# A change to a kernel

A Trainium2 kernel in raw Bass. Each change is traced through the code before it is run; then its result is given, and at the end why.

## The inputs

The reference program's inputs, by name, type and shape:

~~~text
x: float32 [64, 64, 128]
ctx_1024: float32 [64, 64, 128]
g_xattn: float32 [1]
g_ffn: float32 [1]
L0_xattn_ln1_g: float32 [128]
L0_xattn_ln1_b: float32 [128]
L0_xattn_ln2_g: float32 [128]
L0_xattn_ln2_b: float32 [128]
L0_xattn_Wq: float32 [128, 128]
L0_xattn_Wk: float32 [128, 128]
L0_xattn_Wv: float32 [128, 128]
L0_xattn_Wfc: float32 [128, 128]
L0_ffn_Wg: float32 [128, 8]
L0_ffn_Ws1: float32 [128, 256]
L0_ffn_Ws3: float32 [128, 256]
L0_ffn_Ws2: float32 [256, 128]
L0_ffn_We1: float32 [8, 128, 256]
L0_ffn_We3: float32 [8, 128, 256]
L0_ffn_We2: float32 [8, 256, 128]
~~~

## The kernel

This version passes the check below. Parts that the changes do not touch are left out, as marked.

~~~python
from contextlib import ExitStack
import concourse.bass as bass
from concourse import mybir
ALU = mybir.AluOpType
ACT = mybir.ActivationFunctionType
AX_X = mybir.AxisListType.X
F32 = mybir.dt.float32
F32R = mybir.dt.float32r
I32 = mybir.dt.int32
P = 128
EPS = 1e-5
def gated_attention_and_experts(nc, x, ctx_in, g_xattn, g_ffn, ln1_g, ln1_b, ln2_g, ln2_b,
                                wq, wk, wv, wfc, wg, ws1, ws3, ws2, we1, we3, we2, out, w_dram):
    B, L, D = x.shape
    E, _, F = we1.shape
    HEADS = 16
    HD = D // HEADS
    SCALE = float(HD) ** -0.5
    NT = B * L // P
    HG = HEADS // 4
    CG = HG * HD
    NE = E + 1
    FH = F // P
    CH = 4
    NC = NT // CH
    CT = CH * P
    UP = 2 * F
    EW = UP + FH * D
    WALL = NE * EW
    WSL = 2 * P
    SPLITS = WALL // WSL
    WS_FROM = 4
    CLEARED_FIRST = 9
    T = B * L
    ROWS = CT
    HALF = ROWS // 2
    FULLS = 12
    HALVES = 7
    DYN = FULLS + HALVES
    SLOTS = E + DYN
    JMAX = T // ROWS
    STARTS = 2 * E + 1
    HIGHEST = E - 1
    TS = T + HALF
    XROWS = E * TS + ROWS
    XW = D + 2
    NOWHERE = 1000.0
    LARGEST = 1e38
    ZROWS = 8
    YROWS = 2 * T + SLOTS * ROWS
    XALL = -(-XROWS // (P * ZROWS)) * P * ZROWS
    WBUF = 5
    OWN = 3
    XT = 3
    YBUF = 4
    RING = 6
    XBUF = 4
    SHARED = NC
    BEFORE = SHARED - 2
    LB = 4
    MVS = 4 * LB
    UNITS = SHARED + SLOTS
    GROUPS = [(0, 8), (8, 16), (16, 24), (24, 32)]
    NG = len(GROUPS)
    QW = 4 * HD
    QT = D // QW
    NHP = HEADS // 2
    assert B % 2 == 0 and L == 64 and D == P and WALL % WSL == 0 and T % ROWS == 0 and NT == 32
# ... lines 69 to 72 left out
    xs = nc.dram_tensor("expert_rows", (XALL, XW), F32).ap()
    ys = nc.dram_tensor("token_sums", (YROWS, D), F32).ap()
    with ExitStack() as stack:
        def sb(name, shape, dt=F32):
            return stack.enter_context(nc.sbuf_tensor(name, shape, dt))
        def sem(name):
            return stack.enter_context(nc.semaphore(name))
        x_sb = sb("x_sb", [P, NT, D])
        c_sb = sb("c_sb", [P, NT, XW])
# ... lines 82 to 84 left out
        xT_hi = sb("xT_hi", [P, NC, CT], F32R)
        xT_lo = sb("xT_lo", [P, NC, CT], F32R)
# ... lines 87 to 133 left out
        GT = max(z - a for a, z in GROUPS)
# ... lines 135 to 138 left out
        carry = sb("carry", [P, NG + 1, E])
        pos = sb("pos", [P, 2, NT], I32)
        ones = sb("ones", [P, P])
# ... lines 142 to 144 left out
        more_than = sb("more_than", [P, 2, E, JMAX])
# ... lines 146 to 158 left out
        key_step = sb("key_step", [P, STARTS])
        place_at = sb("place_at", [P, DYN])
        slot_e = sb("slot_e", [P, DYN])
        slot_late = sb("slot_late", [P, DYN])
        slot_at = sb("slot_at", [P, DYN])
        slot_w = sb("slot_w", [P, DYN], I32)
        slot_row = sb("slot_row", [P, DYN], I32)
# ... lines 166 to 177 left out
        got2 = xT_lo[:, :, :].bitcast(F32).rearrange("p c (k d) -> p (c k) d", d=D)
        h_hi = sb("h_hi", [P, 2 * FH, CT], F32R)
        h_lo = sb("h_lo", [P, 2 * FH, CT], F32R)
        x_spare = {low: (xT_lo if low else xT_hi)[:, XT:BEFORE, :].rearrange("p c t -> p (c t)") for low in (False, True)}
        def by_tile(v):
            return v.rearrange("p (t e) -> p t e", e=E)
        ps = stack.enter_context(nc.psum_tensor("ps", [P, 8, 512], F32))
# ... lines 185 to 197 left out
        p_totals = ps[:, 7, 2 * D + 64:2 * D + 64 + E]
# ... lines 199 to 250 left out
        g_ready = sem("g_ready")
# ... lines 252 to 254 left out
        y_ready = sem("y_ready")
# ... lines 256 to 260 left out
        counted = sem("counted")
        ranked = sem("ranked")
        pos_ready = sem("pos_ready")
        totals_ready = sem("totals_ready")
        slots_ready = sem("slots_ready")
        scattered = sem("scattered")
        wbuf_in = [sem(f"wbuf{i}_in") for i in range(WBUF)]
        xrows_in = [sem(f"xrows{i}_in") for i in range(XBUF)]
        rows_turned = sem("rows_turned")
        rows_hi = sem("rows_hi")
# ... lines 271 to 284 left out
        FIRST, LAST = -3, NT + 5
        def attention_steps(step, first):
            for t in range(FIRST, LAST + 1):
                step(t, t % 2)
                if t == NT:
                    first()
        def expert_units(unit):
            for n in range(UNITS):
                unit(n)
        def within(i):
            return not isinstance(i, int) or 0 <= i < NT
        def reused(i, n=2):
            return not isinstance(i, int) or i >= n
        def up_bank(q, which):
            return 2 * (1 - q % 2) + which
        def slot_of(n):
            return n - BEFORE if BEFORE <= n < BEFORE + SLOTS else None
        def chunk_of(n):
            return n if n < BEFORE else n - SLOTS
        def expert_of(s):
            return s if s < HIGHEST else HIGHEST if s == SLOTS - 1 else None
        def found_of(s):
            return s - HIGHEST if HIGHEST <= s < SLOTS - 1 else None
        def groups_of(s):
            d = found_of(s)
            return CH if d is not None and d < FULLS else CH // 2
        def columns(n):
            s = slot_of(n)
            return CT if s is None else groups_of(s) * P
        def pieces(n):
            return columns(n) * FH // CT
        FIRST_PIECE = [0]
        for n in range(UNITS):
            FIRST_PIECE.append(FIRST_PIECE[n] + pieces(n))
        UNIT_OF = [n for n in range(UNITS) for _ in range(pieces(n))]
        def pieces_of(n):
            return range(FIRST_PIECE[n], FIRST_PIECE[n + 1])
        def lead(n):
            return 0 if n < 0 else UNIT_OF[min(FIRST_PIECE[n + 1] + 1, len(UNIT_OF) - 1)]
        def raised_in(n):
            return range(lead(n - 1) + 1, lead(n) + 1)
        def in_piece(n, f):
            return slice(0, CT) if pieces(n) == FH else slice(f * HALF, (f + 1) * HALF)
        def piece_of(n, f):
            return FIRST_PIECE[n] + min(f, pieces(n) - 1)
        def stores(s):
            return 16 * sum(groups_of(r) for r in range(s % YBUF, s, YBUF))
        def all_stores(m, but=0):
            return 16 * sum(groups_of(r) for r in range(m, SLOTS - but, YBUF))
        def yrows(s):
            return (yrows_a if s % YBUF < 2 else yrows_b)[:, s % 2, 0:groups_of(s) * P]
        def wbuf(b, low):
            if b < OWN:
                return (wbuf_lo if low else wbuf_hi)[:, b, :]
            return x_spare[low][:, (b - OWN) * EW:(b - OWN + 1) * EW]
        def w_of(n, low):
            s = slot_of(n)
            if s is not None and found_of(s) is not None:
                return wbuf(found_of(s) % WBUF, low)
            e = E if s is None else expert_of(s)
            return (w_lo if low else w_hi)[:, e * EW:(e + 1) * EW]
        def w_up(n, low, which, f):
            at = which * F + f * P
            return w_of(n, low)[:, at:at + P]
        def w_down(n, low, f):
            at = UP + f * D
            return w_of(n, low)[:, at:at + D]
        def x_chunk(n):
            return chunk_of(n) if slot_of(n) is None else slot_of(n) % XT
        def xT_tile(t, i):
            flat = t[:, :, :].rearrange("p c t -> p (c t)")
            return flat[:, i * P:(i + 1) * P] if isinstance(i, int) else flat[:, bass.ts(i, P)]
        def splits(t):
            return range(max(2 * (t - WS_FROM), 0), min(2 * (t - WS_FROM) + 2, SPLITS))
        def w_slice(j):
            return slice(j * WSL, (j + 1) * WSL)
        GATE_STEP = [14, 22, 30, None]
        COUNT_STEP = [16, 24, 32, None]
        RANK_STEP = [17, 25, 33, None]
        TAIL_UNIT = 0
        TURN_FROM = 1
        def turned_in(n):
            if n < BEFORE - 1:
                return []
            later = [u for u in raised_in(n + 1) if slot_of(u) is not None] if n + 1 < UNITS else []
            return list(raised_in(n)) + later if n == BEFORE - 1 else later
        def scatter_tiles(t):
            if 18 <= t < NT:
                return range(t - 18, t - 17)
            return {NT: [14], NT + 1: [15], NT + 2: [16], NT + 3: [17], NT + 4: [18], NT + 5: [19]}.get(t, [])
        def x2_bank(t):
            return p_x2 if t <= NT else p_x2_turn if t == NT + 1 else p_x2_late
        IN_FROM = [0, 4, 8, 20]
        def stats_tiles(t):
            if t < 2:
                return {-2: [4, 5], -1: [6, 7], 0: [8, 9], 1: [10, 11]}.get(t, [])
            return [t + 10] if t + 10 < NT else []
        @block.sync
        def _(sp):
            for k, (i0, i1) in enumerate(zip(IN_FROM, IN_FROM[1:] + [NT])):
                sp.dma_start(c_sb[:, i0:i1, 0:D], ct[:, i0:i1, :]).then_inc(c_in[k], 16)
                sp.dma_start(x_sb[:, i0:i1, :], xt[:, i0:i1, :]).then_inc(x_in[k], 16)
                if k == 0:
                    sp.wait_ge(small_in, 16 * 7)
                    sp.wait_ge(w_in, 64)
            blocks = xs.rearrange("(n p r) d -> n p (r d)", p=P, r=ZROWS)
            def load_slice(j):
                if j >= RING:
                    sp.wait_ge(w_split, j - RING + 1)
                e, part = divmod(j, 3)
                if part < 2:
                    src = ((we1, we3)[part][e] if e < E else (ws1, ws3)[part])
                    to = w_raw[:, j % RING, :]
                else:
                    src = (we2[e] if e < E else ws2).rearrange("(h f) d -> f h d", f=P)
                    to = w_raw[:, j % RING, :].rearrange("p (h d) -> p h d", h=FH)
                sp.dma_start(to, src).then_inc(w_slice_in[j % RING], 16)
            def clear_rows(n):
                sp.dma_start(blocks[n], zeros[:, :]).then_inc(rows_zero, 16)
            for j in range(SPLITS):
                load_slice(j)
                if j == RING - 1:
                    sp.wait_ge(zeros_set, 2)
                    for n in range(CLEARED_FIRST):
                        clear_rows(n)
# ... lines 410 to 413 left out
            def load_rows(s):
                e, d = expert_of(s), found_of(s)
                at = e * TS if d is None else sp.value_load(slot_row[0:1, d:d + 1], min_val=0, max_val=XROWS - ROWS)
                if s >= XBUF:
                    sp.wait_ge(rows_lo, s - XBUF + 1)
                k = groups_of(s)
                rows = xs[at:at + k * P, :] if d is None else xs[bass.ds(at, k * P), :]
                sp.dma_start(xrows[:, s % XBUF, 0:k, :].rearrange("p k d -> p (k d)"),
                             rows.rearrange("(p r) d -> p (r d)", p=P)).then_inc(xrows_in[s % XBUF], 16)
            def load_weights(d):
                b = d % WBUF
                e = sp.value_load(slot_w[0:1, d:d + 1], min_val=0, max_val=(E - 1) * EW)
                if d >= WBUF:
                    sp.wait_ge(y_ready, BEFORE + HIGHEST + d - WBUF + 1)
                elif d >= OWN:
                    sp.wait_ge(g_ready, FIRST_PIECE[BEFORE])
                for low, of in ((False, w_hi), (True, w_lo)):
                    sp.dma_start(wbuf(b, low).bitcast(F32), of[:, bass.ds(e, EW)].bitcast(F32)).then_inc(wbuf_in[b], 16)
            sp.wait_ge(w_split, SPLITS)
            sp.wait_ge(slots_ready, 1)
            for d in range(OWN):
                load_weights(d)
            sp.wait_ge(scattered, 16 * 2 * NT)
            for s in range(XBUF + 2):
                load_rows(s)
            for d in range(OWN, WBUF):
                load_weights(d)
# ... lines 441 to 444 left out
                    load_weights(found_of(s) + WBUF)
            def load_sums(to, at, landed):
                for c in range(NC):
                    sp.dma_start(to[:, c * CH:(c + 1) * CH, :].rearrange("p t d -> p (t d)"),
                                 ys[at + c * CT:at + (c + 1) * CT, :].rearrange("(p r) d -> p (r d)", p=P)).then_inc(
                                     landed[c], 16)
            sp.wait_ge(rows_lo, SLOTS)
            for m in range(YBUF):
                sp.wait_ge(ys_stored[m], all_stores(m, 1))
            load_sums(got1, 0, got_lower)
            sp.wait_ge(y_ready, UNITS)
            for m in range(YBUF):
                sp.wait_ge(ys_stored[m], all_stores(m))
            load_sums(got2, T, got_higher)
            for c in range(NC):
                o = slice(c * CH, (c + 1) * CH)
                sp.wait_ge(result_ready, c + 1)
                sp.dma_start(ot[:, o, :], x_sb[:, o, :]).then_inc(out_done, 16)
            sp.wait_ge(out_done, 16 * NC)
        @block.gpsimd
        def _(pool):
# ... lines 466 to 476 left out
            pool.wait_ge(mask_step, 3)
            pool.tensor_tensor(head_ab[:, 0:2, :], head_ab[:, 0:2, :], head_ab[:, 2:4, :], ALU.add).then_inc(mask_step, 1)
            pool.wait_ge(mask_step, 4)
            pool.tensor_tensor(head_mask[:, :], head_ab[:, 0, :], head_ab[:, 1, :], ALU.add).then_inc(mask_ready, 1)
            pool.wait_ge(mask_ready, 1)
            pool.iota(order[:, :], [[-1, E]], base=E, channel_multiplier=0,
                      allow_small_or_imprecise_dtypes=True).then_inc(consts_ready, 1)
            pool.memset(minus_half[:, :, :], -0.5)
            pool.memset(eps[:, :, :], EPS).then_inc(scale_step, 1)
            pool.wait_ge(scale_step, 1)
            def tables(part):
# ... lines 488 to 494 left out
                if part == 1:
# ... lines 496 to 504 left out
                    pool.iota(carry[:, 0, :], [[TS // P, E]], base=0, channel_multiplier=0,
                              allow_small_or_imprecise_dtypes=True).then_inc(table_step, 1)
                if part == 2:
                    pool.wait_ge(table_step, 2)
# ... lines 509 to 527 left out
            def scatter(i):
                pool.wait_ge(pos_ready, 1 + [i < z for _, z in GROUPS].index(True))
                if i == 0:
                    pool.wait_ge(rows_zero, 16 * (XALL // (P * ZROWS)))
                for k in range(2):
                    pool.indirect_dma_start(out=xs, out_offset=bass.IndirectOffsetOnAxis(pos[:, k, i:i + 1], 0),
                                            in_=c_sb[:, i, :], in_offset=None).then_inc(scattered, 16)
            def scale_first(k, part):
                o = slice(k * LB % MVS, k * LB % MVS + LB)
                one = scale_in[:, o, 1]
                at = k * SC + 1
                if part == 0:
                    pool.wait_ge(aggr_done, (k + 1) * LB)
                    if k > 0:
                        pool.wait_ge(scale_ready, k)
                    pool.tensor_tensor(var_eps[:, :, :], mv[:, o, :, 1], eps[:, :, :], ALU.add).then_inc(scale_step, 1)
                    pool.wait_ge(scale_step, at + 1)
                    pool.tensor_tensor(one, var_eps[:, :, 1], minus_half[:, :, 1], ALU.pow).then_inc(scale_step, 1)
                if part == 1:
                    pool.wait_ge(scale_step, at + 2)
                    pool.tensor_tensor(var_x[:, :], mv[:, o, 1, 1], one, ALU.mult).then_inc(scale_step, 1)
                    pool.wait_ge(scale_step, at + 3)
                    pool.tensor_tensor(var_x[:, :], var_x[:, :], one, ALU.mult).then_inc(scale_step, 1)
                    pool.wait_ge(scale_step, at + 4)
                    pool.tensor_tensor(var_x[:, :], var_x[:, :], eps[:, :, 0], ALU.add).then_inc(scale_step, 1)
                if part == 2:
                    pool.wait_ge(scale_step, at + 5)
                    pool.tensor_tensor(rstd_b[:, :], var_x[:, :], minus_half[:, :, 0], ALU.pow).then_inc(scale_step, 1)
                    pool.wait_ge(scale_step, at + 6)
                    pool.tensor_tensor(one, rstd_b[:, :], one, ALU.mult).then_inc(scale_step, 1)
                if part == 3:
                    pool.wait_ge(scale_step, at + 7)
                    pool.tensor_tensor(scale_in[:, o, 0], var_eps[:, :, 0], minus_half[:, :, 0],
                                       ALU.pow).then_inc(scale_ready, 1)
            SC = 7
            def step(t, b):
                m = 1 - b
                i = t + 1
# ... lines 566 to 601 left out
            def scatter_sums(n):
                s = slot_of(n)
                pool.wait_ge(y_taken, n + 1)
                for k in range(groups_of(s)):
                    pool.indirect_dma_start(out=ys, out_offset=bass.IndirectOffsetOnAxis(y_at[:, s, k:k + 1], 0),
                                            in_=yrows(s)[:, k * D:(k + 1) * D], in_offset=None).then_inc(
                                                ys_stored[s % YBUF], 16)
            def unit(n):
                if n == TAIL_UNIT:
                    for i in range(20, 24):
                        scatter(i)
                if n == TAIL_UNIT + 1:
                    for i in range(24, 32):
                        scatter(i)
                if n >= TURN_FROM and slot_of(n - 1) is not None:
                    scatter_sums(n - 1)
# ... lines 618 to 622 left out
        def _(act):
# ... lines 624 to 632 left out
            def gate_exponentials(g):
                t0, t1 = GROUPS[g]
                if g > 0:
                    act.wait_ge(pos_ready, g)
                act.wait_ge(logits_ready, t1)
                act.activation(by_tile(gate_tmp[:, 0, 0:(t1 - t0) * E]), p_logit[:, t0:t1, :], ACT.Exp,
                               scale=-1.0).then_inc(gate_exp, 1)
# ... lines 640 to 701 left out
            def silu(n):
                for q in pieces_of(n):
                    act.wait_ge(g_ready, q + 1)
                    if q >= 2:
                        act.wait_ge(h_done, q - 1)
                    else:
                        act.wait_ge(o_ready, NT)
                    act.activation(act_g[:, q % 2, :], ps[:, up_bank(q, 0), :], ACT.Silu).then_inc(silu_done, 1)
            def high(n):
                for q in pieces_of(n):
                    act.wait_ge(h_done, q + 1)
                    if q >= 4:
                        act.wait_ge(y_ready, UNIT_OF[q - 4] + 1)
                    act.activation(h_hi[:, q % 4, :], h[:, q % 2, :], ACT.Copy).then_inc(h_hi_done, 1)
            def high_rows(n):
                act.wait_ge(rows_turned, slot_of(n) + 1)
                act.wait_ge(g_ready, FIRST_PIECE[(x_chunk(n) if slot_of(n) < XT else n - XT) + 1])
                w = columns(n)
                act.activation(xT_hi[:, x_chunk(n), 0:w], ps[:, 7, 0:w], ACT.Copy).then_inc(rows_hi, 1)
            def take_sums(n):
                act.wait_ge(y_ready, n + 1)
                if n >= 2:
                    act.wait_ge(y_turned, n - 1)
                w = columns(n)
                act.activation(yT[:, n % 2, 0:w], ps[:, 4 + n % 2, 0:w], ACT.Copy).then_inc(yT_ready, 1)
            def first():
                silu(0)
                high(0)
            def unit(n):
                if n == TAIL_UNIT:
                    gate_exponentials(NG - 1)
                turned, raised = turned_in(n), raised_in(n)
                if n == BEFORE - 1:
                    take_sums(n)
                for slot in turned:
                    high_rows(slot)
                for one in raised:
                    silu(one)
                for one in raised:
                    high(one)
                if n != BEFORE - 1:
                    take_sums(n)
            def scale_sums():
                for c in range(NC):
                    act.wait_ge(got_lower[c], 16)
                    if c == 0:
                        act.wait_ge(shares_ready, 1)
                    for i in range(c * CH, (c + 1) * CH):
                        last = act.activation(got1[:, i, :], got1[:, i, :], ACT.Copy, scale=top1[:, i:i + 1])
                    last.then_inc(scaled, 1)
# ... lines 752 to 755 left out
        def _(dve):
# ... lines 757 to 763 left out
            def then(instruction):
                count[0] += 1
                instruction.then_inc(route, 1)
                dve.wait_ge(route, count[0])
            def routing(g, part):
# ... lines 769 to 773 left out
                def spread(v):
                    return v.unsqueeze(2).broadcast_to(full)
                def turned(v):
                    return v[:, 0:E * m].rearrange("p (e t) -> p t e", e=E)
                def pick(scores, top, which, picked):
                    then(dve.tensor_tensor(key, scores, spread(top), ALU.is_equal))
                    then(dve.tensor_tensor(key, key, late, ALU.mult))
                    then(dve.tensor_reduce(which, key, AX_X, ALU.max))
                    then(dve.tensor_tensor(picked, key, spread(which), ALU.is_equal))
# ... lines 783 to 807 left out
            def places(g):
                t0, t1 = GROUPS[g]
                tiles, m = slice(t0, t1), t1 - t0
                both = [P, 2, m, E]
                picks = gate_tmp[:, 2:4, 0:m * E].rearrange("p k (t e) -> p k t e", e=E)
                at = gate_tmp[:, 0:2, 0:m * E].rearrange("p k (t e) -> p k t e", e=E)
                dve.wait_ge(ranked, g + 1)
                then(dve.tensor_tensor(at, p_rank[:, 0:E * m].rearrange("p (e t) -> p t e", e=E).unsqueeze(1)
                                       .broadcast_to(both), picks, ALU.mult))
                then(dve.tensor_reduce(place_of[:, :, 0:m], at, AX_X, ALU.add))
                dve.tensor_copy(pos[:, :, tiles], place_of[:, :, 0:m]).then_inc(pos_ready, 1)
            def shares(part):
                if part == 0:
                    dve.reciprocal(top1[:, :], top1[:, :])
                    then(dve.reciprocal(top2[:, :], top2[:, :]))
                    then(dve.tensor_tensor(share[:, :], top1[:, :], top2[:, :], ALU.add))
                if part == 1:
                    then(dve.reciprocal(share[:, :], share[:, :]))
                    then(dve.tensor_scalar(share[:, :], share[:, :], gate3[:, 0:1], None, ALU.mult))
                    then(dve.tensor_tensor(top1[:, :], top1[:, :], share[:, :], ALU.mult))
                if part == 2:
                    dve.tensor_tensor(lower_first[:, :], first_pick[:, :], rank[:, :], ALU.is_gt)
                    then(dve.tensor_tensor(lower_second[:, :], rank[:, :], first_pick[:, :], ALU.is_gt))
                    then(dve.tensor_tensor(top2[:, :], top2[:, :], share[:, :], ALU.mult))
                if part == 3:
                    dve.tensor_tensor(share_tmp[:, 0, :], top1[:, :], lower_first[:, :], ALU.mult)
                    dve.tensor_tensor(share_tmp[:, 1, :], top2[:, :], lower_second[:, :], ALU.mult)
                    dve.tensor_tensor(share_tmp[:, 2, :], top1[:, :], lower_second[:, :], ALU.mult)
                    then(dve.tensor_tensor(share_tmp[:, 3, :], top2[:, :], lower_first[:, :], ALU.mult))
                if part == 4:
                    dve.tensor_tensor(top1[:, :], share_tmp[:, 0, :], share_tmp[:, 1, :], ALU.add)
                    dve.tensor_tensor(top2[:, :], share_tmp[:, 2, :], share_tmp[:, 3, :], ALU.add).then_inc(shares_ready, 1)
            def slot_table():
                def over(v, shape, axis):
                    return v.unsqueeze(axis).broadcast_to(shape)
                dve.wait_ge(totals_ready, 1)
                everyone = [P, 2, E, JMAX]
                then(dve.tensor_tensor(cmp_j[:, :, :, :],
                                       p_totals.unsqueeze(1).unsqueeze(3).broadcast_to(everyone), more_than[:, :, :, :],
                                       ALU.is_gt))
                then(dve.tensor_reduce(blocks_of[:, :, :], cmp_j[:, :, :, :], AX_X, ALU.add))
                then(dve.tensor_tensor(blocks_of[:, 1, :], blocks_of[:, 1, :], blocks_of[:, 0, :], ALU.subtract))
                shape = [P, 2, E + 1, E]
                then(dve.tensor_tensor(cmp_e[:, :, :, :], earlier[:, :, :].unsqueeze(1).broadcast_to(shape),
                                       blocks_of[:, :, :].unsqueeze(2).broadcast_to(shape), ALU.mult))
                then(dve.tensor_reduce(blocks_to[:, :, :], cmp_e[:, :, :, :], AX_X, ALU.add))
                fulls = blocks_to[:, 0, E:E + 1]
                dve.tensor_scalar(start_at[:, 0:E], blocks_to[:, 0, 0:E], 2.0, None, ALU.mult)
                then(dve.scalar_tensor_tensor(out=start_at[:, E:STARTS], in0=fulls.broadcast_to([P, E + 1]), scalar=2.0,
                                              in1=blocks_to[:, 1, :], op0=ALU.mult, op1=ALU.add))
                then(dve.scalar_tensor_tensor(out=key_row[:, 1:1 + STARTS], in0=start_at[:, :], scalar=-float(HALF),
                                              in1=base_row[:, :], op0=ALU.mult, op1=ALU.add))
                odd = key_row[:, 1 + E:1 + 2 * E]
                then(dve.scalar_tensor_tensor(out=odd, in0=blocks_of[:, 0, :], scalar=float(ROWS), in1=odd,
                                              op0=ALU.mult, op1=ALU.add))
                dve.tensor_tensor(key_step[:, :], key_row[:, 1:1 + STARTS], key_row[:, 0:STARTS], ALU.subtract)
                then(dve.scalar_tensor_tensor(out=place_at[:, :], in0=before_it[:, 1, :], scalar=fulls,
                                              in1=before_it[:, 0, :], op0=ALU.min, op1=ALU.add))
                shape = [P, DYN, STARTS]
                then(dve.tensor_tensor(started[:, :, :], over(place_at[:, :], shape, 2), over(start_at[:, :], shape, 1),
                                       ALU.is_ge))
                then(dve.tensor_tensor(weighed[:, :, :], started[:, :, :], over(expert_step[:, :], shape, 1), ALU.mult))
                then(dve.tensor_reduce(slot_e[:, :], weighed[:, :, :], AX_X, ALU.add))
                then(dve.tensor_tensor(weighed[:, :, :], started[:, :, :], over(key_step[:, :], shape, 1), ALU.mult))
                then(dve.tensor_reduce(slot_at[:, :], weighed[:, :, :], AX_X, ALU.add))
                then(dve.tensor_scalar(slot_w[:, :], slot_e[:, :], float(EW), None, ALU.mult))
                then(dve.tensor_scalar(slot_late[:, :], slot_e[:, :], -1.0, float(E), ALU.mult, ALU.add))
                then(dve.scalar_tensor_tensor(out=slot_at[:, :], in0=place_at[:, :], scalar=float(HALF),
                                              in1=slot_at[:, :], op0=ALU.mult, op1=ALU.add))
                dve.tensor_scalar(slot_row[:, :], slot_at[:, :], float(E * TS), None, ALU.min).then_inc(slots_ready, 1)
            def normalise(i, b):
                if within(i):
                    dve.wait_ge(scale_ready, i // LB + 1)
                    if reused(i):
                        dve.wait_ge(norm_turned, i - 1)
                    o = i % MVS
                    dve.tensor_scalar(norm[:, b, 0, :], c_sb[:, i, 0:D], mv[:, o, 0, 0:1], scale_in[:, o, 0:1],
                                      ALU.subtract, ALU.mult)
                    dve.tensor_scalar(norm[:, b, 1, :], x_sb[:, i, :], mv[:, o, 1, 0:1], scale_in[:, o, 1:2],
                                      ALU.subtract, ALU.mult).then_inc(norm_ready, 1)
            def first_stats(tiles):
                for j, i in enumerate(tiles):
                    if i in IN_FROM:
                        dve.wait_ge(c_in[IN_FROM.index(i)], 16)
                        dve.wait_ge(x_in[IN_FROM.index(i)], 16)
                    if i >= 2:
                        dve.wait_ge(aggr_done, i - 1)
                    dve.bn_stats(stats[:, i % 2, 0, :], c_sb[:, i, 0:D])
                    dve.bn_stats(stats[:, i % 2, 1, :], x_sb[:, i, :]).then_inc(stats_done, 1)
            def first_aggregates(tiles):
                for i in tiles:
                    dve.wait_ge(stats_done, i + 1)
                    dve.bn_aggr(mv[:, i % MVS, 0, :], stats[:, i % 2, 0, :])
                    dve.bn_aggr(mv[:, i % MVS, 1, :], stats[:, i % 2, 1, :]).then_inc(aggr_done, 1)
            def step(t, b):
# ... lines 903 to 939 left out
                    dve.wait_ge(fc_ready, i + 1)
                if t in RANK_STEP:
                    places(RANK_STEP.index(t))
                if within(i):
                    if isinstance(i, int) and i == 0:
                        dve.wait_ge(gate_ready, 1)
                    dve.scalar_tensor_tensor(out=x_sb[:, i, :], in0=p_out, scalar=gate[:, 0:1], in1=x_sb[:, i, :],
                                             op0=ALU.mult, op1=ALU.add).then_inc(x2_ready, 1)
                if within(t - 3):
                    dve.wait_ge(stats2_done, t - 2)
# ... lines 950 to 965 left out
                if within(i):
                    dve.wait_ge(aggr2_done, i + 1)
                    dve.tensor_scalar(var2_eps[:, m:m + 1], mv2[:, m, 1:2], EPS, None, ALU.add).then_inc(var2_done, 1)
            def hidden(units):
                raised = [q for n in units for q in pieces_of(n)]
                for q in raised:
                    dve.wait_ge(u_ready, q + 1)
                    dve.wait_ge(silu_done, q + 1)
                    if q >= 2:
                        dve.wait_ge(low_done, q - 1)
                    dve.tensor_tensor(h[:, q % 2, :], ps[:, up_bank(q, 1), :], act_g[:, q % 2, :],
                                      ALU.mult).then_inc(h_done, 1)
                for q in raised:
                    dve.wait_ge(h_hi_done, q + 1)
                    if q >= 4:
                        dve.wait_ge(y_ready, UNIT_OF[q - 4] + 1)
                    dve.tensor_tensor(h_lo[:, q % 4, :], h[:, q % 2, :], h_hi[:, q % 4, :].bitcast(F32),
                                      ALU.subtract).then_inc(low_done, 1)
            def low_rows(n):
                s = slot_of(n)
                k, w = groups_of(s), columns(n)
                dve.wait_ge(xrows_in[s % XBUF], 16 * (s // XBUF + 1))
                if s >= 2:
                    dve.wait_ge(rows_lo, s - 1)
                dve.scalar_tensor_tensor(out=second[:, s % 2, 0:k], in0=xrows[:, s % XBUF, 0:k, D + 1],
                                         scalar=float(E - expert_of(s)) if found_of(s) is None else
                                         slot_late[:, found_of(s):found_of(s) + 1],
                                         in1=xrows[:, s % XBUF, 0:k, D], op0=ALU.not_equal,
                                         op1=ALU.add).then_inc(second_found, 1)
                dve.wait_ge(rows_hi, s + 1)
                c = x_chunk(n)
                dve.tensor_tensor(xT_lo[:, c, 0:w], ps[:, 7, 0:w], xT_hi[:, c, 0:w].bitcast(F32), ALU.subtract)
                dve.wait_ge(second_found, s + 1)
                dve.scalar_tensor_tensor(out=y_at[:, s, 0:k], in0=second[:, s % 2, 0:k], scalar=float(T),
                                         in1=nowhere[:, s, 0:k], op0=ALU.mult, op1=ALU.min).then_inc(rows_lo, 1)
            def add_sums(n):
                dve.wait_ge(y_turned, n + 1)
                s = slot_of(n)
                if s is None:
                    c = chunk_of(n)
                    to = x_sb[:, c * CH:(c + 1) * CH, :].rearrange("p t d -> p (t d)")
                    dve.scalar_tensor_tensor(out=to, in0=ps[:, 6, :], scalar=gate3[:, 0:1], in1=to, op0=ALU.mult,
                                             op1=ALU.add).then_inc(y_taken, 1)
                else:
                    if s >= YBUF:
                        dve.wait_ge(ys_stored[s % YBUF], stores(s))
                    dve.tensor_copy(yrows(s), ps[:, 6, 0:columns(n)]).then_inc(y_taken, 1)
            def unit(n):
# ... lines 1014 to 1018 left out
                    slot_table()
                if TAIL_UNIT + 2 <= n < TAIL_UNIT + 7:
                    shares(n - TAIL_UNIT - 2)
                if n == BEFORE - 1:
                    add_sums(n - 1)
                for slot in turned_in(n):
                    low_rows(slot)
                hidden(raised_in(n))
                if n >= TURN_FROM and n != BEFORE - 1:
                    add_sums(n - 1)
            def combine():
                dve.wait_ge(y_taken, UNITS)
                for c in range(NC):
                    dve.wait_ge(scaled, c + 1)
                    o = slice(c * CH, (c + 1) * CH)
                    dve.tensor_tensor(x_sb[:, o, :], x_sb[:, o, :], got1[:, o, :], ALU.add).then_inc(lower_added, 1)
                dve.wait_ge(shares_ready, 1)
                for c in range(NC):
                    dve.wait_ge(lower_added, c + 1)
                    dve.wait_ge(got_higher[c], 16)
                    for i in range(c * CH, (c + 1) * CH):
                        last = dve.scalar_tensor_tensor(out=x_sb[:, i, :], in0=got2[:, i, :], scalar=top2[:, i:i + 1],
                                                        in1=x_sb[:, i, :], op0=ALU.mult, op1=ALU.add)
                    last.then_inc(result_ready, 1)
            for i in range(0, LB, 2):
                first_stats([i, i + 1])
                first_aggregates([i, i + 1])
            attention_steps(step, lambda: hidden([0]))
            expert_units(unit)
            add_sums(UNITS - 1)
            combine()
        @block.tensor
        def _(pe):
            pe.wait_ge(consts_ready, 1)
            pe.wait_ge(w_in, 64)
            def count_before(g):
                t0, t1 = GROUPS[g]
                m = (t1 - t0) * E
                pe.wait_ge(counted, g + 1)
                pe.matmul(p_rank[:, 0:m], not_before[:, :], chosen[:, 0:m], start=True, stop=False)
                pe.matmul(p_rank[:, 0:m], ones[:, :], so_far[:, 0:m], start=False, stop=False)
                pe.matmul(p_rank[:, 0:m].rearrange("p (e t) -> p e t", e=E), ones[:, :],
                          carry[:, g, :].unsqueeze(2).broadcast_to([P, E, t1 - t0]), start=False,
                          stop=True).then_inc(ranked, 1)
            def step(t, b):
                m = 1 - b
# ... lines 1065 to 1075 left out
                def scores(part, done):
                    for g in range(2):
                        for s in range(2):
                            c = slice(CG * (2 * g + part), CG * (2 * g + part) + CG)
                            o = slice(L * s, L * s + L)
                            last = pe.matmul(ps[o, 2 + g, HG * L * part:HG * L * (part + 1)], qT[c, b, o],
                                             k_mask[c, b, s, :, :].rearrange("p h k -> p (h k)"), start=True, stop=True)
                    last.then_inc(done, 1)
# ... lines 1084 to 1096 left out
                if within(t - 3) or within(t - 6):
                    pe.wait_ge(x2_ready, min(t - 2, NT) if isinstance(t, int) else t - 2)
                i = t - 6
                if within(i):
# ... lines 1101 to 1103 left out
                    pe.matmul(p_logit[:, i, :], xT_f32[:, b, :], wg_raw[:, :], start=True,
                              stop=True).then_inc(logits_ready, 1)
                if t in RANK_STEP:
                    count_before(RANK_STEP.index(t))
                i = t + 1
                if within(i):
                    pe.wait_ge(sT_ready, i + 1)
                    if reused(i, 1):
                        pe.wait_ge(k_out, i)
                    pe.matmul(p_k, wk_sb[:, :], sT[:, m, :], start=True, stop=True).then_inc(k_ready, 1)
                i = t - 1
                if within(i):
# ... lines 1116 to 1138 left out
                if within(i):
                    pe.wait_ge(attn_ready, i + 1)
                    if within(t + 1):
                        pe.wait_ge(k_out, t + 2)
                    pe.matmul(p_out, attnT[:, b, :], wfc_sb[:, :], start=True, stop=True).then_inc(fc_ready, 1)
                i = t - 5
                if within(i):
# ... lines 1146 to 1183 left out
            def up(n):
                s = slot_of(n)
                if s is None:
                    pe.wait_ge(xT_lo_ready, (chunk_of(n) + 1) * CH)
                else:
                    pe.wait_ge(rows_lo, s + 1)
                    d = found_of(s)
                    if d is not None:
                        pe.wait_ge(wbuf_in[d % WBUF], 32 * (d // WBUF + 1))
                for q in pieces_of(n):
                    up_piece(n, q)
            def down(n):
                m = n % 2
                for f in range(FH):
                    q = piece_of(n, f)
                    pe.wait_ge(low_done, q + 1)
                    if f == 0 and n >= 2:
                        pe.wait_ge(yT_ready, n - 1)
                    o = ps[:, 4 + m, 0:columns(n)]
                    hi = h_hi[:, q % 4, in_piece(n, f)]
                    pe.matmul(o, w_down(n, False, f), hi, start=f == 0, stop=False)
                    pe.matmul(o, w_down(n, True, f), hi, start=False, stop=False)
                    last = pe.matmul(o, w_down(n, False, f), h_lo[:, q % 4, in_piece(n, f)], start=False, stop=f == FH - 1)
                last.then_inc(y_ready, 1)
            def turn_rows(n):
                s = slot_of(n)
                pe.wait_ge(xrows_in[s % XBUF], 16 * (s // XBUF + 1))
                if s > 0:
                    pe.wait_ge(rows_lo, s)
                else:
                    pe.wait_ge(slots_ready, 1)
                for k in range(groups_of(s)):
                    last = pe.transpose(ps[:, 7, k * P:(k + 1) * P], xrows[:, s % XBUF, k, 0:D], ident[:, :])
                last.then_inc(rows_turned, 1)
            def turn_sums(n):
                pe.wait_ge(yT_ready, n + 1)
                if n == 0:
                    pe.wait_ge(xT_f32_ready, NT - 3)
                else:
                    pe.wait_ge(y_taken, n)
                for k in range(columns(n) // P):
                    last = pe.transpose(ps[:, 6, k * P:(k + 1) * P], yT[:, n % 2, k * P:(k + 1) * P], ident[:, :])
                last.then_inc(y_turned, 1)
            def first():
                pe.wait_ge(xT_f32_ready, NT - 4)
                up_piece(0, 1)
            def unit(n):
                if n == TAIL_UNIT + 1:
                    pe.wait_ge(gate_exp, NG)
                    pe.wait_ge(counted, NG)
                    pe.matmul(p_totals, ones[:, :], carry[:, NG, :], start=True, stop=True).then_inc(totals_ready, 1)
                    count_before(NG - 1)
                if n == BEFORE - 1:
                    down(n)
                    turn_sums(n - 1)
                turned, raised = turned_in(n), raised_in(n)
                k = 2 if n == BEFORE - 1 else 1
                for slot in turned[:k]:
                    turn_rows(slot)
                for one in raised[:1]:
                    up(one)
                for slot in turned[k:]:
                    turn_rows(slot)
                for one in raised[1:]:
                    up(one)
                if n != BEFORE - 1:
                    down(n)
                    if n >= TURN_FROM:
                        turn_sums(n - 1)
            attention_steps(step, first)
            expert_units(unit)
            turn_sums(UNITS - 1)
_INS = ['x', 'ctx_1024', 'g_xattn', 'g_ffn', 'L0_xattn_ln1_g', 'L0_xattn_ln1_b', 'L0_xattn_ln2_g', 'L0_xattn_ln2_b',
        'L0_xattn_Wq', 'L0_xattn_Wk', 'L0_xattn_Wv', 'L0_xattn_Wfc', 'L0_ffn_Wg', 'L0_ffn_Ws1', 'L0_ffn_Ws3',
        'L0_ffn_Ws2', 'L0_ffn_We1', 'L0_ffn_We3', 'L0_ffn_We2']
_OUTS = [((64, 64, 128), 'float32')]
def kernel(**inputs):
# ... lines 1261 to 1266 left out
    for name in _INS:
        a = _np.ascontiguousarray(inputs[name])
        arrays[f"in_{name}_dram"] = a
        args.append(nc.dram_tensor(f"in_{name}_dram", a.shape, _mybir.dt.from_np(a.dtype), kind="ExternalInput").ap())
    for i, (shape, dtype) in enumerate(_OUTS):
        dt = _mybir.dt.from_np(_np.dtype(dtype))
        args.append(nc.dram_tensor(f"out_{i}_dram", shape, dt, kind="ExternalOutput").ap())
    args.append(nc.dram_tensor("routing_weights", (32, 8, 128), _mybir.dt.float32).ap())
# ... lines 1275 to 1279 left out
~~~

## The check

Each version is built for the chip and then run in the instruction-level simulator with its race detector on. The run must end, and the outputs must be finite and agree with the reference within bounds. A version can fail by a data race, a semaphore race, a deadlock, NaN or inf, wrong values, a read of memory that it has not written, or a refusal by the build. The simulator fills memory that was never written with NaN and refuses most reads of bytes that still belong to an earlier tile.

## Change 1, to the kernel above

~~~diff
--- before.py
+++ after.py
@@ -49,19 +49,22 @@
     ZROWS = 8
     YROWS = 2 * T + SLOTS * ROWS
     XALL = -(-XROWS // (P * ZROWS)) * P * ZROWS
-    WBUF = 5
+    WBUF = 4
     OWN = 3
     XT = 3
     YBUF = 4
     RING = 6
     XBUF = 4
     SHARED = NC
-    BEFORE = SHARED - 2
+    AHEAD = 5
+    EARLY = 3
     LB = 4
     MVS = 4 * LB
     UNITS = SHARED + SLOTS
     GROUPS = [(0, 8), (8, 16), (16, 24), (24, 32)]
     NG = len(GROUPS)
+    LATE_FROM = GROUPS[EARLY][0]
+    LATE_DONE = 16 * 2 * (NT - LATE_FROM)
     QW = 4 * HD
     QT = D // QW
     NHP = HEADS // 2
@@ -159,6 +162,8 @@
         key_step = sb("key_step", [P, STARTS])
         place_at = sb("place_at", [P, DYN])
         slot_e = sb("slot_e", [P, DYN])
+        few = sb("few", [P, E])
+        need = sb("need", [P, E], I32)
         slot_late = sb("slot_late", [P, DYN])
         slot_at = sb("slot_at", [P, DYN])
         slot_w = sb("slot_w", [P, DYN], I32)
@@ -178,7 +183,7 @@
         got2 = xT_lo[:, :, :].bitcast(F32).rearrange("p c (k d) -> p (c k) d", d=D)
         h_hi = sb("h_hi", [P, 2 * FH, CT], F32R)
         h_lo = sb("h_lo", [P, 2 * FH, CT], F32R)
-        x_spare = {low: (xT_lo if low else xT_hi)[:, XT:BEFORE, :].rearrange("p c t -> p (c t)") for low in (False, True)}
+        x_spare = {low: (xT_lo if low else xT_hi)[:, XT:AHEAD, :].rearrange("p c t -> p (c t)") for low in (False, True)}
         def by_tile(v):
             return v.rearrange("p (t e) -> p t e", e=E)
         ps = stack.enter_context(nc.psum_tensor("ps", [P, 8, 512], F32))
@@ -263,7 +268,9 @@
         pos_ready = sem("pos_ready")
         totals_ready = sem("totals_ready")
         slots_ready = sem("slots_ready")
-        scattered = sem("scattered")
+        scattered = [sem(f"scattered{k}") for k in range(2)]
+        first_totals = sem("first_totals")
+        need_ready = sem("need_ready")
         wbuf_in = [sem(f"wbuf{i}_in") for i in range(WBUF)]
         xrows_in = [sem(f"xrows{i}_in") for i in range(XBUF)]
         rows_turned = sem("rows_turned")
@@ -297,10 +304,14 @@
             return not isinstance(i, int) or i >= n
         def up_bank(q, which):
             return 2 * (1 - q % 2) + which
+        def unit_of(s):
+            return AHEAD + s
         def slot_of(n):
-            return n - BEFORE if BEFORE <= n < BEFORE + SLOTS else None
+            return n - AHEAD if AHEAD <= n < AHEAD + SLOTS else None
         def chunk_of(n):
-            return n if n < BEFORE else n - SLOTS
+            return n if n < AHEAD else n - SLOTS
+        def unit_of_chunk(c):
+            return c if c < AHEAD else c + SLOTS
         def expert_of(s):
             return s if s < HIGHEST else HIGHEST if s == SLOTS - 1 else None
         def found_of(s):
@@ -364,10 +375,7 @@
         TAIL_UNIT = 0
         TURN_FROM = 1
         def turned_in(n):
-            if n < BEFORE - 1:
-                return []
-            later = [u for u in raised_in(n + 1) if slot_of(u) is not None] if n + 1 < UNITS else []
-            return list(raised_in(n)) + later if n == BEFORE - 1 else later
+            return [u for u in raised_in(n + 1) if slot_of(u) is not None] if n + 1 < UNITS else []
         def scatter_tiles(t):
             if 18 <= t < NT:
                 return range(t - 18, t - 17)
@@ -414,6 +422,11 @@
             def load_rows(s):
                 e, d = expert_of(s), found_of(s)
                 at = e * TS if d is None else sp.value_load(slot_row[0:1, d:d + 1], min_val=0, max_val=XROWS - ROWS)
+                if d is None:
+                    tiles = sp.value_load(need[0:1, e:e + 1], min_val=16, max_val=LATE_DONE)
+                    sp.wait_ge(scattered[1], tiles)
+                else:
+                    sp.wait_ge(scattered[1], LATE_DONE)
                 if s >= XBUF:
                     sp.wait_ge(rows_lo, s - XBUF + 1)
                 k = groups_of(s)
@@ -424,17 +437,20 @@
                 b = d % WBUF
                 e = sp.value_load(slot_w[0:1, d:d + 1], min_val=0, max_val=(E - 1) * EW)
                 if d >= WBUF:
-                    sp.wait_ge(y_ready, BEFORE + HIGHEST + d - WBUF + 1)
+                    sp.wait_ge(y_ready, unit_of(HIGHEST + d - WBUF) + 1)
                 elif d >= OWN:
-                    sp.wait_ge(g_ready, FIRST_PIECE[BEFORE])
+                    sp.wait_ge(g_ready, FIRST_PIECE[AHEAD])
                 for low, of in ((False, w_hi), (True, w_lo)):
                     sp.dma_start(wbuf(b, low).bitcast(F32), of[:, bass.ds(e, EW)].bitcast(F32)).then_inc(wbuf_in[b], 16)
+            sp.wait_ge(need_ready, 1)
+            sp.wait_ge(scattered[0], 16 * 2 * LATE_FROM)
+            for s in range(XBUF):
+                load_rows(s)
             sp.wait_ge(w_split, SPLITS)
             sp.wait_ge(slots_ready, 1)
             for d in range(OWN):
                 load_weights(d)
-            sp.wait_ge(scattered, 16 * 2 * NT)
-            for s in range(XBUF + 2):
+            for s in range(XBUF, XBUF + 2):
                 load_rows(s)
             for d in range(OWN, WBUF):
                 load_weights(d)
@@ -445,6 +461,8 @@
                     load_weights(found_of(s) + WBUF)
             def load_sums(to, at, landed):
                 for c in range(NC):
+                    if to is got2 and c >= AHEAD:
+                        sp.wait_ge(g_ready, FIRST_PIECE[unit_of_chunk(c) + 1])
                     sp.dma_start(to[:, c * CH:(c + 1) * CH, :].rearrange("p t d -> p (t d)"),
                                  ys[at + c * CT:at + (c + 1) * CT, :].rearrange("(p r) d -> p (r d)", p=P)).then_inc(
                                      landed[c], 16)
@@ -452,7 +470,7 @@
             for m in range(YBUF):
                 sp.wait_ge(ys_stored[m], all_stores(m, 1))
             load_sums(got1, 0, got_lower)
-            sp.wait_ge(y_ready, UNITS)
+            sp.wait_ge(y_ready, unit_of(SLOTS))
             for m in range(YBUF):
                 sp.wait_ge(ys_stored[m], all_stores(m))
             load_sums(got2, T, got_higher)
@@ -531,7 +549,7 @@
                     pool.wait_ge(rows_zero, 16 * (XALL // (P * ZROWS)))
                 for k in range(2):
                     pool.indirect_dma_start(out=xs, out_offset=bass.IndirectOffsetOnAxis(pos[:, k, i:i + 1], 0),
-                                            in_=c_sb[:, i, :], in_offset=None).then_inc(scattered, 16)
+                                            in_=c_sb[:, i, :], in_offset=None).then_inc(scattered[int(i >= LATE_FROM)], 16)
             def scale_first(k, part):
                 o = slice(k * LB % MVS, k * LB % MVS + LB)
                 one = scale_in[:, o, 1]
@@ -731,16 +749,13 @@
                 if n == TAIL_UNIT:
                     gate_exponentials(NG - 1)
                 turned, raised = turned_in(n), raised_in(n)
-                if n == BEFORE - 1:
-                    take_sums(n)
                 for slot in turned:
                     high_rows(slot)
                 for one in raised:
                     silu(one)
                 for one in raised:
                     high(one)
-                if n != BEFORE - 1:
-                    take_sums(n)
+                take_sums(n)
             def scale_sums():
                 for c in range(NC):
                     act.wait_ge(got_lower[c], 16)
@@ -875,6 +890,11 @@
                 then(dve.scalar_tensor_tensor(out=slot_at[:, :], in0=place_at[:, :], scalar=float(HALF),
                                               in1=slot_at[:, :], op0=ALU.mult, op1=ALU.add))
                 dve.tensor_scalar(slot_row[:, :], slot_at[:, :], float(E * TS), None, ALU.min).then_inc(slots_ready, 1)
+            def needs():
+                dve.wait_ge(first_totals, 1)
+                then(dve.tensor_tensor(few[:, :], p_totals, more_than[:, 1, :, 0], ALU.is_lt))
+                dve.tensor_scalar(need[:, :], few[:, :], LATE_DONE - 16.0, 16.0, ALU.mult,
+                                  ALU.add).then_inc(need_ready, 1)
             def normalise(i, b):
                 if within(i):
                     dve.wait_ge(scale_ready, i // LB + 1)
@@ -940,6 +960,8 @@
                     dve.wait_ge(fc_ready, i + 1)
                 if t in RANK_STEP:
                     places(RANK_STEP.index(t))
+                if t == RANK_STEP[EARLY - 1]:
+                    needs()
                 if within(i):
                     if isinstance(i, int) and i == 0:
                         dve.wait_ge(gate_ready, 1)
@@ -966,7 +988,7 @@
                 if within(i):
                     dve.wait_ge(aggr2_done, i + 1)
                     dve.tensor_scalar(var2_eps[:, m:m + 1], mv2[:, m, 1:2], EPS, None, ALU.add).then_inc(var2_done, 1)
-            def hidden(units):
+            def hidden(units, between):
                 raised = [q for n in units for q in pieces_of(n)]
                 for q in raised:
                     dve.wait_ge(u_ready, q + 1)
@@ -975,6 +997,7 @@
                         dve.wait_ge(low_done, q - 1)
                     dve.tensor_tensor(h[:, q % 2, :], ps[:, up_bank(q, 1), :], act_g[:, q % 2, :],
                                       ALU.mult).then_inc(h_done, 1)
+                between()
                 for q in raised:
                     dve.wait_ge(h_hi_done, q + 1)
                     if q >= 4:
@@ -1019,13 +1042,12 @@
                     slot_table()
                 if TAIL_UNIT + 2 <= n < TAIL_UNIT + 7:
                     shares(n - TAIL_UNIT - 2)
-                if n == BEFORE - 1:
-                    add_sums(n - 1)
                 for slot in turned_in(n):
                     low_rows(slot)
-                hidden(raised_in(n))
-                if n >= TURN_FROM and n != BEFORE - 1:
-                    add_sums(n - 1)
+                def sums():
+                    if n >= TURN_FROM:
+                        add_sums(n - 1)
+                hidden(raised_in(n), sums)
             def combine():
                 dve.wait_ge(y_taken, UNITS)
                 for c in range(NC):
@@ -1043,7 +1065,7 @@
             for i in range(0, LB, 2):
                 first_stats([i, i + 1])
                 first_aggregates([i, i + 1])
-            attention_steps(step, lambda: hidden([0]))
+            attention_steps(step, lambda: hidden([0], lambda: None))
             expert_units(unit)
             add_sums(UNITS - 1)
             combine()
@@ -1104,6 +1126,9 @@
                     pe.matmul(p_logit[:, i, :], xT_f32[:, b, :], wg_raw[:, :], start=True,
                               stop=True).then_inc(logits_ready, 1)
                 if t in RANK_STEP:
+                    if t == RANK_STEP[EARLY - 1]:
+                        pe.wait_ge(counted, EARLY)
+                        pe.matmul(p_totals, ones[:, :], carry[:, EARLY, :], start=True, stop=True).then_inc(first_totals, 1)
                     count_before(RANK_STEP.index(t))
                 i = t + 1
                 if within(i):
@@ -1233,23 +1258,18 @@
                     pe.wait_ge(counted, NG)
                     pe.matmul(p_totals, ones[:, :], carry[:, NG, :], start=True, stop=True).then_inc(totals_ready, 1)
                     count_before(NG - 1)
-                if n == BEFORE - 1:
-                    down(n)
-                    turn_sums(n - 1)
                 turned, raised = turned_in(n), raised_in(n)
-                k = 2 if n == BEFORE - 1 else 1
-                for slot in turned[:k]:
+                for slot in turned[:1]:
                     turn_rows(slot)
                 for one in raised[:1]:
                     up(one)
-                for slot in turned[k:]:
+                for slot in turned[1:]:
                     turn_rows(slot)
                 for one in raised[1:]:
                     up(one)
-                if n != BEFORE - 1:
-                    down(n)
-                    if n >= TURN_FROM:
-                        turn_sums(n - 1)
+                if n >= TURN_FROM:
+                    turn_sums(n - 1)
+                down(n)
             attention_steps(step, first)
             expert_units(unit)
             turn_sums(UNITS - 1)
~~~

### Trace

1. The diff, hunk by hunk.
 - Constants: `WBUF` 5 to 4; `BEFORE`=6 becomes `AHEAD`=5; `EARLY`=3, `LATE_FROM`, `LATE_DONE`.
 - New SBUF tiles `few`, `need`. `x_spare` spans xT chunks 3 to 4.
 - `scattered` becomes two semaphores; `first_totals` and `need_ready` are added.
 - Helpers `unit_of` and `unit_of_chunk` are added; `turned_in` is simplified.
 - SP: `load_rows` waits on `scattered[1]`, by a register for static slots. Four row loads move ahead of the weight loads. got2 waits on `g_ready` for late chunks and on a lower `y_ready`.
 - Pool: the scatter picks its semaphore by tile.
 - ACT, DVE, PE units: the special cases go; `add_sums` moves inside `hidden`; `turn_sums` precedes `down`.
 - DVE gains `needs`; PE gains an early `p_totals` matmul in bank 7.

2. Sizes. NT=32, CH=4, NC=8, CT=512. `routing_weights` (32, 8, 128) suggests E=8. `load_slice` uses three 256-wide parts per expert, so EW=768 and FH=2. SLOTS = 8+19 = 27. Slots are units 5 to 31; chunks 5 to 7 are units 32 to 34. LATE_FROM=24 and LATE_DONE=16*2*8=256. `x_spare` holds 1024 elements and one spare buffer needs 768, so it fits. The two new tiles add 64 bytes per partition.

3. Pieces. Units 0-4 have two each (0-9), static units 5-11 one each (10-16), full units 12-23 two each (17-40), units 24-31 one each (41-48), units 32-34 two each (49-54). lead(3)=4, lead(4)=6, lead(5)=7. So `turned_in(3)`=[5,6], `raised_in(4)`=[5,6], `turned_in(4)`=[7]. Each slot is turned one unit before it is raised.

4. Does unit 3 close a cycle? PE turns slot 0 (after `slots_ready`), runs up(4), then turns slot 1, waiting `rows_lo` 1. DVE `low_rows(5)` needs `rows_hi` 1, from ACT after `rows_turned` 1 and `g_ready` 2. up(4) writes the banks of pieces 6 and 7, which ACT and DVE released in unit 2. `low_rows(6)` then waits for PE's second turn, which does not need DVE's later `hidden([4])`. Closed. The line that places `slot_table()` is left out; PE emits `totals_ready` in unit 1.

5. Does the new order of `turn_sums` and `add_sums` close a cycle? In unit n, PE `turn_sums(n-1)` needs `yT_ready` n (ACT unit n-1) and `y_taken` n-1 (DVE unit n-1). DVE `add_sums(n-1)` needs that turn, then writes h_lo for raised pieces. `down(n)` needs low_done of unit n's pieces, made in DVE unit n-1 or earlier. Middle trip n=22: turned [24,25], raised [23]; up(23) reuses banks of pieces 37 and 38, finished in unit 21. Last trips: raised(30)=[32], raised(31)=[], raised(32)=[33], raised(33)=[34]. No unit raises more than two pieces. The h_lo ring asks for `y_ready` of piece q-4, in unit n at most, and `down(n)` does not wait for that h_lo. No cycle.

6. Weights with four buffers. `load_weights(d)` waits `y_ready` of the unit holding d-4, after which buffer d%4 is free. Buffers 0 to 3 are preloaded; d=3 waits `g_ready` 10, set by up(4), and SP reaches it after `load_rows(5)`, which needs `rows_lo` 2 from unit 3. No cycle in the printed lines; the loop header at 441-444 is left out.

7. got2 aliases xT_lo. `sp.wait_ge(y_ready, unit_of(SLOTS))` waits 32, covering units 0 to 31, hence chunks 0-2 and the spare in 3-4. Chunks 5, 6, 7 wait `g_ready` through units 32, 33, 34, i.e. 51, 53, 55. `up_piece` is left out, but `high_rows` already treats `g_ready` as the end of xT reads. Those loads never wait for units that need them.

8. Bank 7 at t=33. PE waits `counted` 3, writes p_totals (start and stop), then opens and closes p_rank's group, so no open group loses its bits: `first_mm` clears the bank, but nothing there is mid-accumulation in the printed lines. DVE reads p_totals in `needs` after `places(2)` has waited `ranked` 3, after the rank matmuls. The read completes inside `then`, before DVE issues the following x2. The later totals matmul waits `gate_exp` and `counted` 4; the routing body behind `counted` is partly left out. Operands are legal: one PSUM input, one SBUF input, I32 output in SBUF. The `more_than` writer is in the left-out part of `tables`.

9. Does `need` select correct rows? `few` is 1 where the first 24 tiles give fewer rows than the first threshold. `need` = few*240+16, so 256 or 16. With 768 tokens per group of eight experts' share (about 768 rows each, two picks), most experts take 16. A static slot reads 256 rows, and ranks grow with the tile, so late writes then fall beyond those rows if the threshold is 256. Its table is left out. The values would be right.

10. Now the wait itself. Pool issues, for tiles 24 to 31, sixteen `indirect_dma_start(...)` calls, all with `.then_inc(scattered[int(i >= LATE_FROM)], 16)`, with no wait between the two for one tile, nor on completion between tiles. SP does `tiles = sp.value_load(need[0:1, e:e + 1], min_val=16, max_val=LATE_DONE)` and `sp.wait_ge(scattered[1], tiles)`. With tiles=16 the threshold lies in the middle of a count of 256, while up to sixteen DMAs may be in flight.

11. Can different increments meet it? The Trainium skill's DMA page says that engines finish independently, each posting +1, and that with two DMAs in flight on one semaphore an intermediate count does not tell which landed. So 16 can be made of tile 24's first scatter, its second, or a mixture. Is it closed by any ordering? `pos_ready` 4 releases the whole of tiles 24-31 at once, and only the total 256 would be determinate. No line orders them. The first wait, `scattered[0]` at 768, is the full total and is determinate; so is 256 for found slots.

12. The other DMA waits printed use a total or a separate semaphore: `c_in[k]`, `got_lower[c]`, `xrows_in[s % XBUF]`, `wbuf_in[b]`. `ys_stored` partial counts are held back by `y_taken` before later stores are issued. The wait for 16 has no such hold.

13. Memory side: after 16 the row load of xs runs beside the remaining scatters to xs. The addresses are disjoint by step 9, so a race over memory appears only if the indirect writes are taken over the whole tensor. That is possible and comes no earlier than the wait.

14. Weighing. The unit rework, aliasing and bank 7 hold as far as printed. The one defect found is the register wait at 16 on a semaphore that sixteen unordered DMAs raise, met at the first static load. The consumed rows do not depend on it, so a lenient detector could let it through. The forecast is a semaphore race, with a data race on xs next and a pass possible.

Verdict before the run: it fails with a semaphore race (chance of passing: 39 in 100).

### Result

The version failed with a semaphore race.

~~~text
SemaphoreRace: SP (I-158) waits for semaphore $178 scattered1 >= 16, which can be met by Pool (I-1581) (incremented it to 16) and also by Pool (I-1630) (incremented it to 240): on hardware the wait may pass after either.
~~~

## Trying a fix

Steps 10 and 11 found it: I-158 is the `scattered[1]` wait at `need`'s 16, while Pool's I-1581 (to 16) and I-1630 (to 240) are unordered late scatters. The repair must order every later increment behind the first; one Pool wait supplies that.

~~~diff
--- before.py
+++ after.py
@@ -551,4 +551,6 @@
                     pool.indirect_dma_start(out=xs, out_offset=bass.IndirectOffsetOnAxis(pos[:, k, i:i + 1], 0),
                                             in_=c_sb[:, i, :], in_offset=None).then_inc(scattered[int(i >= LATE_FROM)], 16)
+                    if i == LATE_FROM and k == 0:
+                        pool.wait_ge(scattered[1], 16)
             def scale_first(k, part):
                 o = slice(k * LB % MVS, k * LB % MVS + LB)
~~~

Pool issues the other fifteen late scatters only after the first has landed, so 16 has one source and 256 remains the total. The added wait depends only on a DMA already issued, so it closes no cycle. The hidden risk is a data race on `xs`: early row loads still run beside late scatters, safe only if the check follows actual indices and the left-out threshold is 256. The reworked units are also untested to their end. Chance of passing: 64 in 100.

The patched version passed the check.

The run confirms that 16 now has one source; the patched version was not run on a chip. The patch cures the fault and gives up the overlap of the first late scatter with the other fifteen. "must order every later increment behind the first" is too strong: an unconditional SP wait for 256 would also remove the fault, at the price of the early loads. An increment ordered after SP's wait is safe by the rule too, but here it would deadlock when `need` asks for 256. "safe only if" the threshold "is 256" is a guess at left-out lines, and a larger one would also be safe.

## Why change 1 failed

The deciding rule is in the message and on the Trainium skill's DMA page: with several DMAs in flight on one semaphore, an intermediate count does not say which landed. Before the change, SP waited once for `16 * 2 * NT`, the full total, ahead of every row load.

A chip would probably not be harmed (not run). The first 24 tiles are already awaited in full, and at the low threshold the slot needs no late row. This rests on `more_than`, whose writer is left out.

The trace in hindsight. The forecast was right. Steps 10 and 11 decided it, and the message confirms them.

Step 9 says "768 tokens per group of eight experts' share": 24 tiles hold 3072 tokens, two picks make 6144 rows, and eight experts average 768 rows each. Its conclusion stands. Step 10 says 16 "lies in the middle of a count of 256": it is the first of sixteen steps.

The other recounted numbers agree: pieces, leads, 51/53/55, and 768.

Steps 4, 6, 8 and 9 leaned on left-out lines (the place of `slot_table`, the SP loop, routing, `more_than`). The data race on xs in step 13 was not reported, and the patched version passed although it still lets static loads overlap late scatters.

To carry over. When a change makes a consumer wait for part of a DMA semaphore's total, check that every DMA able to raise it past that value is issued only after the increments that make up the value have been awaited, or after the consumer's wait, even if the consumed bytes do not depend on it.
